# A change to a kernel

A Trainium2 kernel in Tile for eight cores. Each change is traced through the code before it is run; then its result is given, and at the end why.

## The inputs

From the reference program:

~~~python
kernel_name = 'mk_seq_postln_d1_jaxref_r8_615207'
_drawn_inputs = setup_float32
def setup_float32(seed: int=0):
    np.random.seed(seed)
    _w = jnp.asarray
    def _L0_attn_setup():
        import jax, jax.numpy as jnp
        import numpy as np
        from jax import lax
        D_MODEL = 128
        N_HEADS = 8
        D_HEAD = 64
        D_INNER = N_HEADS * D_HEAD
        B, T = (4, 512)
        LN_EPS = 1e-05
        NORM_EPS = 1e-12
        key = jax.random.key(0)
        ks = jax.random.split(key, 6)
        s_proj = (2.0 / (D_MODEL + D_INNER)) ** 0.5
        x = jax.random.normal(ks[0], (B, T, D_MODEL), jnp.float32)
        Wq = jax.random.normal(ks[1], (D_MODEL, D_INNER), jnp.float32) * s_proj
        Wk = jax.random.normal(ks[2], (D_MODEL, D_INNER), jnp.float32) * s_proj
        Wv = jax.random.normal(ks[3], (D_MODEL, D_INNER), jnp.float32) * s_proj
        Wa = jax.random.normal(ks[4], (D_MODEL, D_INNER), jnp.float32) * s_proj
        ba = jnp.full((D_INNER,), 3.0, jnp.float32)
        Wo = jax.random.normal(ks[5], (D_INNER, D_MODEL), jnp.float32) * s_proj
        gamma = jnp.ones((D_MODEL,), jnp.float32)
        beta = jnp.zeros((D_MODEL,), jnp.float32)
        return {'x': x, 'Wq': Wq, 'Wk': Wk, 'Wv': Wv, 'Wa': Wa, 'ba': ba, 'Wo': Wo, 'gamma': gamma, 'beta': beta}
    _L0_attn_in = _L0_attn_setup()
    def _L0_ffn_setup():
        import jax, jax.numpy as jnp
        import numpy as np
        H = 128
        F = 512
        E = 8
        K = 2
        B, S = (2, 128)
        key = jax.random.key(0)
        k0, k1, k2, k3, k4 = jax.random.split(key, 5)
        s = 0.02
        x = jax.random.normal(k0, (B, S, H), dtype=jnp.float32)
        Wr = jax.random.normal(k1, (E, H), dtype=jnp.float32) * s
        W1 = jax.random.normal(k2, (E, H, F), dtype=jnp.float32) * s
        W3 = jax.random.normal(k3, (E, H, F), dtype=jnp.float32) * s
        W2 = jax.random.normal(k4, (E, F, H), dtype=jnp.float32) * s
        return {'x': x, 'Wr': Wr, 'W1': W1, 'W2': W2, 'W3': W3}
    _L0_ffn_in = _L0_ffn_setup()
    _d = {'L0_attn_x': _L0_attn_in['x'], 'L0_attn_Wq': _L0_attn_in['Wq'], 'L0_attn_Wk': _L0_attn_in['Wk'], 'L0_attn_Wv': _L0_attn_in['Wv'], 'L0_attn_Wa': _L0_attn_in['Wa'], 'L0_attn_ba': _L0_attn_in['ba'], 'L0_attn_Wo': _L0_attn_in['Wo'], 'L0_attn_gamma': _L0_attn_in['gamma'], 'L0_attn_beta': _L0_attn_in['beta'], 'L0_ffn_Wr': _L0_ffn_in['Wr'], 'L0_ffn_W1': _L0_ffn_in['W1'], 'L0_ffn_W2': _L0_ffn_in['W2'], 'L0_ffn_W3': _L0_ffn_in['W3']}
    _x0 = _d['L0_attn_x']
    _d['L0_attn_x'] = jax.random.normal(jax.random.fold_in(jax.random.key(0), 1), (16, 256, 128), dtype=_x0.dtype)
    del _x0
    return _d
def setup_float32(seed=0):
    import zlib
    import numpy as np
    out = dict(_drawn_inputs(seed))
    spreads = {'L0_attn_ba': (3.0, 0.2), 'L0_attn_gamma': (1.0, 0.2), 'L0_attn_beta': (0.0, 0.1)}
    factors = {'L0_ffn_Wr': 7.781, 'L0_ffn_W1': 6.858, 'L0_ffn_W2': 6.834, 'L0_ffn_W3': 6.823}
    for name, (base, spread) in spreads.items():
        noise = np.random.default_rng([zlib.crc32(name.encode()), seed]).standard_normal(out[name].shape)
        drawn = base * np.exp(spread * noise) if base else spread * noise
        out[name] = jnp.asarray(drawn.astype(out[name].dtype))
    for name, factor in factors.items():
        out[name] = (out[name] * factor).astype(out[name].dtype)
    return out
def setup_inputs():
    return {k: jnp.asarray(v).astype(jnp.bfloat16) for k, v in setup_float32(0).items()}
~~~

## The kernel

This version passes the check below.

~~~python
import numpy as np
import concourse.bass as bass
import concourse.tile as tile
from concourse import mybir
F32 = mybir.dt.float32
F32R = mybir.dt.float32r
F16 = mybir.dt.float16
BF = mybir.dt.bfloat16
ALU = mybir.AluOpType
ACTF = mybir.ActivationFunctionType
LN2 = 0.6931471805599453
def input_shard_spec():
    return {"L0_attn_x": (("core_a", "core_b", "hbm"), None, None)}
def _consts():
    p = np.arange(128)[:, None]
    f = np.arange(128)[None, :]
    ident = (p == f).astype(np.float32)
    cmask = (f >= p).astype(np.float32)
    m0 = -(p > f).astype(np.float32)
    m1 = (p <= f).astype(np.float32)
    row0 = np.broadcast_to(p == 0, (128, 128)).astype(np.float32)
    hind = np.stack([(p[:, 0] < 64), (p[:, 0] >= 64)], axis=1).astype(np.float32)
    return np.concatenate([ident, row0, m0, m1, cmask, hind], axis=1)
class _Op:
    __slots__ = ("eng", "cost", "fn", "deps", "new", "use", "prio", "end", "succ", "pad")
class _Plan:
    LAT = {("PE", "PE"): 0.0, ("PE", "ACT"): 0.19, ("PE", "DVE"): 0.19, ("POOL", "POOL"): 0.1}
    def __init__(self):
        self.ops, self.users = [], {}
    def add(self, eng, cost, fn, *deps, new=(), use=(), base=0.0, pad=None):
        o = _Op()
        o.eng, o.cost, o.fn, o.new, o.use, o.prio, o.pad = eng, cost, fn, list(new), list(use), base, pad
        o.deps = [d for d in deps if d is not None]
        o.end, o.succ = None, []
        for d in o.deps:
            d.succ.append(o)
        for t in o.new + o.use:
            self.users.setdefault(t, []).append(o)
        self.ops.append(o)
        return o
    def order(self, nbanks, slack=0.12, start=0.0):
        for o in reversed(self.ops):
            o.prio = o.cost + max([o.prio] + [q.prio + 0.12 for q in o.succ])
        free = {"PE": start, "ACT": start, "DVE": start, "POOL": start}
        bank_at = [0.0] * nbanks
        holder = [None] * nbanks
        where, todo, out = {}, list(self.ops), []
        while todo:
            for k in range(nbanks):
                t = holder[k]
                if t is not None and all(u.end is not None for u in self.users[t]):
                    bank_at[k], holder[k] = max(u.end for u in self.users[t]) + 0.12, None
            avail = sorted((bank_at[k], k) for k in range(nbanks) if holder[k] is None)
            cand = []
            for o in todo:
                if any(d.end is None for d in o.deps):
                    continue
                late = o.pad is not None and o.pad[0] == "h"
                ok = [a for a in avail if late or a[1] != nbanks - 1]
                if len(o.new) > len(ok):
                    continue
                est = max([free[o.eng]] + [d.end + self.LAT.get((d.eng, o.eng), 0.14) for d in o.deps])
                if o.new:
                    est = max(est, ok[len(o.new) - 1][0])
                cand.append((est, o, ok))
            best = {}
            for est, o, _ in cand:
                best[o.eng] = min(best.get(o.eng, 1e9), est)
            eng = min(best, key=best.get)
            est, o, ok = max((c for c in cand if c[1].eng == eng and c[0] <= best[eng] + slack), key=lambda c: (c[1].prio, -c[0]))
            gap = est - free[eng]
            for n, t in enumerate(o.new):
                k = ok[n][1]
                where[t], holder[k] = k, t
            free[eng] = o.end = est + o.cost
            todo.remove(o)
            out.append((est, len(out), o, gap))
        out.sort(key=lambda r: (r[0], r[1]))
        return out, where
def kernel(tc, ins, outs):
    nc = tc.nc
    out = outs[0]
    x = ins["L0_attn_x"]
    V, S, G, T, Y = nc.vector, nc.scalar, nc.gpsimd, nc.tensor, nc.sync
    c16n = _consts()
    import ml_dtypes
    c16d = nc.inline_tensor(c16n.astype(ml_dtypes.bfloat16))
    with (
        tc.sbuf_pool(name="const", bufs=1) as cp,
        tc.sbuf_pool(name="work", bufs=1) as wp,
        tc.sbuf_pool(name="rot", bufs=6) as rp,
        tc.psum_pool(name="ps", bufs=1) as pp,
    ):
        xt = wp.tile([128, 4, 128], BF, name="xt")
        for b in range(2):
            Y.dma_start(out=xt[:, 2 * b:2 * b + 2, :], in_=x[b, :, :].rearrange("(p c) d -> p c d", c=2))
        c16 = cp.tile([128, 642], BF, name="c16")
        S.dma_start(out=c16[:], in_=c16d[:, :])
        gb = cp.tile([128, 2], BF, name="gb")
        Y.dma_start(out=gb[:, 0:1], in_=ins["L0_attn_gamma"][:].rearrange("(p o) -> p o", o=1))
        Y.dma_start(out=gb[:, 1:2], in_=ins["L0_attn_beta"][:].rearrange("(p o) -> p o", o=1))
        ba = cp.tile([128, 512], BF, name="ba")
        V.memset(ba[:].bitcast(mybir.dt.uint32), 0)
        Y.dma_start(out=ba[0:1, :], in_=ins["L0_attn_ba"][:].rearrange("(o f) -> o f", o=1))
        wr = cp.tile([8, 128], BF, name="wr")
        Y.dma_start(out=wr[:], in_=ins["L0_ffn_Wr"][:, :])
        wts = {}
        for n in ("Wa", "Wk", "Wv", "Wq"):
            wts[n] = cp.tile([128, 512], F32R, name=n)
            G.dma_start(out=wts[n][:], in_=ins["L0_attn_" + n][:, :])
        wa, wk, wq, wv = (wts[n] for n in ("Wa", "Wk", "Wq", "Wv"))
        wo = cp.tile([128, 4, 128], F32R, name="wo")
        last = G.dma_start(out=wo[:], in_=ins["L0_attn_Wo"][:, :].rearrange("(i p) d -> p i d", p=128))
        w1 = cp.tile([128, 8, 512], BF, name="w1")
        w3 = cp.tile([128, 8, 512], BF, name="w3")
        w2 = cp.tile([128, 8, 4, 128], BF, name="w2")
        with tc.issue_after(last.ins):
            for h in range(2):
                e2 = slice(4 * h, 4 * h + 4)
                G.dma_start(out=w1[:, e2, :], in_=ins["L0_ffn_W1"][e2, :, :].rearrange("e p f -> p e f"))
                G.dma_start(out=w3[:, e2, :], in_=ins["L0_ffn_W3"][e2, :, :].rearrange("e p f -> p e f"))
                G.dma_start(out=w2[:, e2, :, :], in_=ins["L0_ffn_W2"][e2, :, :].rearrange("e (p c) d -> p e c d", c=4))
        identb, row0 = c16[:, 0:128], c16[:, 128:256]
        cmask = c16[:, 512:640]
        hind = c16[:, 640:642]
        idf = cp.tile([128, 128], F32, name="idf")
        V.tensor_copy(idf[:], identb)
        identf = idf[:]
        eps = cp.tile([128, 1], F32, name="eps")
        V.memset(eps[:], 1e-5)
        c8 = cp.tile([128, 1], F32, name="c8")
        V.memset(c8[:], 8.0 * LN2)
        zt = cp.tile([128, 512], BF, name="zt")
        V.memset(zt[:].bitcast(mybir.dt.uint32), 0)
        mcum = cp.tile([128, 2, 128], F16, name="mcum")
        V.tensor_copy(mcum[:].rearrange("p a b -> p (a b)"), c16[:, 256:512])
        gbf = cp.tile([128, 2], F32, name="gbf")
        V.tensor_copy(gbf[:], gb[:])
        wrT = cp.tile([128, 8], BF, name="wrT")
        id16 = cp.tile([128, 128], F16, name="id16")
        V.tensor_copy(id16[:], identb)
        vz = []
        for b in range(2):
            t = wp.tile([128, 2, 4, 4, 64], F32R, name=f"vz{b}")
            (V if b == 0 else G).memset(t[:, :, :, 1:3, :].bitcast(F32), 0.0)
            vz.append(t)
        every = wp.tile([128, 2, 8, 256], BF, name="every")
        mine = [wp.tile([128, 256], BF, name=f"mine{b}") for b in range(2)]
        plan = _Plan()
        add = plan.add
        ps, sb = {}, {}
        PE, ACT, DVE, POOL = "PE", "ACT", "DVE", "POOL"
        def tile(name, shape, dt=F32, pool=None):
            sb[name] = (pool or wp).tile(shape, dt, name=name)
            return sb[name]
        def pv(name, n, pat=None, **k):
            ap = ps[name][:, 0:n]
            return ap.rearrange(pat, **k) if pat else ap
        cm = cmask.rearrange("p (o f) -> p o f", o=1).broadcast_to([128, 2, 128])
        expset = []
        def newton(y, v, t, src, dep, eng, e, cost):
            d = add(eng, cost, lambda: e.tensor_scalar(v[:], src, 1e-5, None, ALU.add), dep)
            d = add(eng, cost, lambda: e.tensor_scalar(y[:].bitcast(mybir.dt.int32), v[:].bitcast(mybir.dt.int32), -0.5, 1597463007.0, ALU.mult, ALU.add), d)
            for _ in range(3):
                d = add(eng, cost, lambda: e.tensor_tensor(t[:], y[:], y[:], ALU.mult), d)
                d = add(eng, cost, lambda: e.tensor_tensor(t[:], t[:], v[:], ALU.mult), d)
                d = add(eng, cost, lambda: e.tensor_scalar(t[:], t[:], -0.5, 1.5, ALU.mult, ALU.add), d)
                d = add(eng, cost, lambda: e.tensor_tensor(y[:], y[:], t[:], ALU.mult), d)
            return d
        def stats(tag, src, dep, how, use=()):
            st, mv, rs = tile("st" + tag, [128, 2, 6]), tile("mv" + tag, [128, 2, 2]), tile("rs" + tag, [128, 2])
            ag = []
            for j in range(2):
                d = add(DVE, 0.2, lambda j=j: V.bn_stats(st[:, j, :], src(j)), dep, use=use)
                ag.append(add(DVE, 0.08, lambda j=j: V.bn_aggr(mv[:, j, :], st[:, j, :]), d))
            if how == "pool":
                nv, nt = tile("nv" + tag, [128, 2]), tile("nt" + tag, [128, 2])
                a = add(POOL, 0.05, lambda: None, *ag)
                return mv, rs, newton(rs, nv, nt, mv[:, :, 1], a, POOL, G, 0.2)
            d = add(ACT, 0.19, lambda: S.activation(rs[:], mv[:, :, 1], ACTF.Ln, bias=eps[:]), *ag, how)
            d = add(ACT, 0.1, lambda: S.activation(rs[:], rs[:], ACTF.Exp, scale=-0.5), d)
            return mv, rs, d
        R = [dict() for _ in range(2)]
        tab6 = add(ACT, 1.28, lambda: S.preload_act_table_set("natural_log_exp_and_others"))
        def attention(b):
            r = R[b]
            x_b = xt[:, 2 * b:2 * b + 2, :]
            mv, rs, d = stats(f"a{b}", lambda j: x_b[:, j, :], None, tab6)
            expset.append(d)
            xh = tile(f"xh{b}", [128, 2, 128])
            xhT, xnT = f"xhT{b}", tile(f"xnT{b}", [128, 256], F32R)
            tr = []
            for j in range(2):
                q = add(DVE, 0.26, lambda j=j: V.tensor_scalar(xh[:, j, :], x_b[:, j, :], mv[:, j, 0:1], rs[:, j:j + 1], ALU.subtract, ALU.mult), d)
                tr.append(add(PE, 0.15, lambda j=j: T.transpose(pv(xhT, 256)[:, 128 * j:128 * (j + 1)], xh[:, j, :], identf), q,
                              new=[xhT] if j == 0 else [], use=[xhT] if j else []))
            xn = add(DVE, 0.45, lambda: V.tensor_scalar(xnT[:].rearrange("p (q j) -> p j q", j=2), pv(xhT, 256, "p (j q) -> p j q", j=2),
                                                        gbf[:, 0:1], gbf[:, 1:2], ALU.mult, ALU.add), *tr, use=[xhT])
            sp = tile(f"sp{b}", [128, 2, 512], F16)
            spd = []
            for j in range(2):
                zt_ = f"z{b}{j}"
                u = tile(f"u{b}{j}", [128, 512])
                def zmm(j=j, zt_=zt_):
                    T.matmul(pv(zt_, 512), row0, ba[:], start=True, stop=False)
                    T.matmul(pv(zt_, 512), xnT[:, 128 * j:128 * (j + 1)], wa[:], start=False, stop=True)
                z = add(PE, 0.53, zmm, xn, new=[zt_])
                uu = add(ACT, 0.48, lambda u=u, zt_=zt_: S.activation(u[:], pv(zt_, 512), ACTF.Exp, scale=-1.0), z, tab6, use=[zt_])
                spd.append(add(ACT, 0.52, lambda u=u, j=j: S.activation(sp[:, j, :], u[:], ACTF.Ln, bias=1.0), uu))
            expset.extend(spd)
            kh, qh = tile(f"kh{b}", [128, 4, 256], F32R), tile(f"qh{b}", [128, 4, 256], F32R)
            ssn = f"ss{b}"
            hat, ssd = [], []
            for ip in range(2):
                isl = slice(2 * ip, 2 * ip + 2)
                Pn, kn, qn = f"P{b}{ip}", f"k{b}{ip}", f"q{b}{ip}"
                em, ep = tile(f"em{b}{ip}", [128, 2, 256]), tile(f"ep{b}{ip}", [128, 2, 256])
                ksq = tile(f"ksq{b}{ip}", [128, 2, 256], BF)
                def pmm(ip=ip, Pn=Pn):
                    for k in range(2):
                        i = 2 * ip + k
                        for j in range(2):
                            T.matmul(pv(Pn, 512)[:, 256 * k + 128 * j:256 * k + 128 * (j + 1)], sp[:, j, 128 * i:128 * (i + 1)], mcum[:, j, :], start=True, stop=True)
                def kqmm(w, n, ip=ip):
                    for k in range(2):
                        i = 2 * ip + k
                        T.matmul(pv(n, 512)[:, 256 * k:256 * (k + 1)], w[:, 128 * i:128 * (i + 1)], xnT[:], start=True, stop=True)
                P = add(PE, 0.3, pmm, *spd, new=[Pn], pad=Pn)
                e1 = add(ACT, 0.48, lambda em=em, Pn=Pn: S.activation(em[:].rearrange("p a b -> p (a b)"), pv(Pn, 512), ACTF.Exp), P, use=[Pn])
                e2 = add(ACT, 0.48, lambda ep=ep, Pn=Pn: S.activation(ep[:].rearrange("p a b -> p (a b)"), pv(Pn, 512), ACTF.Exp, scale=-1.0), P, use=[Pn])
                expset.extend([e1, e2])
                K = add(PE, 0.27, lambda kn=kn, ip=ip: kqmm(wk, kn, ip), P, new=[kn], pad=kn)
                Q = add(PE, 0.27, lambda qn=qn, ip=ip: kqmm(wq, qn, ip), P, e1, new=[qn], pad=qn)
                sq = add(ACT, 0.48, lambda ksq=ksq, kn=kn: S.activation(ksq[:].rearrange("p a b -> p (a b)"), pv(kn, 512), ACTF.Square), K, use=[kn])
                hk = add(DVE, 0.6, lambda isl=isl, kn=kn, em=em: V.tensor_tensor(kh[:, isl, :], pv(kn, 512, "p (a b) -> p a b", a=2), em[:], ALU.mult), K, e1, use=[kn])
                hq = add(DVE, 0.6, lambda isl=isl, qn=qn, ep=ep: V.tensor_tensor(qh[:, isl, :], pv(qn, 512, "p (a b) -> p a b", a=2), ep[:], ALU.mult), Q, e2, use=[qn])
                hat.append((hk, hq))
                def ssmm(ip=ip, ksq=ksq):
                    for k in range(2):
                        i = 2 * ip + k
                        for j in range(2):
                            T.matmul(pv(ssn, 16)[:, 8 * j + 2 * i:8 * j + 2 * i + 2], ksq[:, k, 128 * j:128 * (j + 1)], hind, start=True, stop=True)
                ssd.append(add(PE, 0.1, ssmm, sq, new=[ssn] if ip == 0 else [], use=[ssn] if ip else []))
            rn = tile(f"rn{b}", [128, 2, 8])
            d = add(DVE, 0.08, lambda: V.tensor_scalar(rn[:].rearrange("p a b -> p (a b)"), pv(ssn, 16), 1e-24, None, ALU.max), *ssd, use=[ssn])
            d = add(ACT, 0.11, lambda: S.activation(rn[:], rn[:], ACTF.Ln, scale=65536.0), d)
            rnd = add(ACT, 0.2, lambda: S.activation(rn[:], rn[:], ACTF.Exp, scale=-0.5, bias=c8[:]), d)
            expset.append(rnd)
            vzd = []
            for j in range(2):
                vn = f"v{b}{j}"
                m = add(PE, 0.27, lambda j=j, vn=vn: T.matmul(pv(vn, 512), xnT[:, 128 * j:128 * (j + 1)], wv[:], start=True, stop=True), xn, ssd[1], new=[vn], pad=vn)
                vzd.append(add(DVE, 0.6, lambda j=j, vn=vn: V.tensor_tensor(
                    vz[b][:, j, :, ::3, :], pv(vn, 512, "p (i two d) -> p i two d", i=4, two=2),
                    rn[:, j, :].rearrange("p (i two o) -> p i two o", two=2, o=1).broadcast_to([128, 4, 2, 64]), ALU.mult), m, rnd, use=[vn]))
            at = tile(f"at{b}", [128, 4, 2, 3, 128], F32R)
            oT = tile(f"oT{b}", [128, 4, 256], F32R)
            ypn = f"yp{b}"
            last = []
            for i in range(4):
                hk, hq = hat[i // 2]
                sn = [f"s{b}{i}{par}" for par in range(2)]
                def smm(i=i, sn=sn):
                    for par in range(2):
                        rows = slice(64 * par, 64 * par + 64)
                        T.matmul(pv(sn[par], 256), kh[rows, i, 0:128], qh[rows, i, :], start=True, stop=True)
                    for par in range(2):
                        rows = slice(64 * par, 64 * par + 64)
                        T.matmul(ps[sn[par]][:, 256:384], kh[rows, i, 128:256], qh[rows, i, 128:256], start=True, stop=True)
                s = add(PE, 0.4, smm, hk, hq, new=sn, pad=sn[0])
                ad = []
                for par in range(2):
                    ad.append(add(ACT, 0.16, lambda i=i, par=par, sn=sn: S.activation(at[:, i, par, 1, :], ps[sn[par]][:, 128:256], ACTF.Copy), s, use=[sn[par]]))
                    ad.append(add(DVE, 0.34, lambda i=i, par=par, sn=sn: V.tensor_tensor(
                        at[:, i, par, 0::2, :], pv(sn[par], 384, "p (a b) -> p a b", a=3)[:, 0::2, :], cm, ALU.mult), s, use=[sn[par]]))
                on = f"o{b}{i}"
                def avmm(i=i, on=on):
                    for par in range(2):
                        T.matmul(pv(on, 256), vz[b][:, 0, i, 2 * par:2 * par + 2, :].rearrange("p a b -> p (a b)"),
                                 at[:, i, par, 0:2, :].rearrange("p a b -> p (a b)"), start=(par == 0), stop=False, skip_group_check=True)
                    for par in range(2):
                        T.matmul(ps[on][:, 128:256], vz[b][:, 1, i, 2 * par:2 * par + 2, :].rearrange("p a b -> p (a b)"),
                                 at[:, i, par, 2, :], start=False, stop=True, skip_group_check=True)
                a = add(PE, 0.53, avmm, *ad, *vzd, new=[on], pad=on)
                o = add(ACT, 0.27, lambda i=i, on=on: S.activation(oT[:, i, :], pv(on, 256), ACTF.Copy), a, use=[on])
                def proj(i=i):
                    for j in range(2):
                        T.matmul(pv(ypn, 256)[:, 128 * j:128 * (j + 1)], oT[:, i, j::2], wo[:, i, :],
                                 start=(i == 0 and j == 0), stop=(i == 3), skip_group_check=True)
                last = [add(PE, 0.27, proj, o, *last, new=[ypn] if i == 0 else [], use=[ypn] if i else [])]
            y = tile(f"y{b}", [128, 2, 128])
            r["y"] = y
            r["yd"] = add(DVE, 0.34, lambda: V.scalar_tensor_tensor(y[:], x_b, 2.0, pv(ypn, 256, "p (a b) -> p a b", a=2), ALU.mult, ALU.add), *last, use=[ypn])
        def norm1(b):
            r = R[b]
            y = r["y"]
            mv, rs, d = stats(f"b{b}", lambda j: y[:, j, :], r["yd"], tab6 if b == 0 else "pool")
            if b == 0:
                expset.append(d)
            r.update(mv=mv, rs=rs, rsd=d)
        def router(b, tab):
            r = R[b]
            y, mv, rs, d = r["y"], r["mv"], r["rs"], r["rsd"]
            x1 = tile(f"x1{b}", [128, 2, 128])
            xpn = f"xp{b}"
            x1d, tr = [], []
            for j in range(2):
                x1d.append(add(DVE, 0.26, lambda j=j: V.tensor_scalar(x1[:, j, :], y[:, j, :], mv[:, j, 0:1], rs[:, j:j + 1], ALU.subtract, ALU.mult), d))
                tr.append(add(PE, 0.2, lambda j=j: T.transpose(pv(xpn, 256)[:, 128 * j:128 * (j + 1)], x1[:, j, :], identf), x1d[j],
                              new=[xpn] if j == 0 else [], use=[xpn] if j else []))
            xhi, xlo = tile(f"xhi{b}", [128, 256], BF), tile(f"xlo{b}", [128, 256], BF)
            x16 = tile(f"x16{b}", [128, 2, 128], F16)
            hi = add(ACT, 0.27, lambda: S.activation(xhi[:], pv(xpn, 256), ACTF.Copy), *tr, use=[xpn])
            lo = add(DVE, 0.34, lambda: V.tensor_tensor(xlo[:], pv(xpn, 256), xhi[:], ALU.subtract), hi, use=[xpn])
            h16 = add(ACT, 0.31, lambda: S.activation(x16[:], x1[:], ACTF.Copy), *x1d)
            lgn, yan = f"lg{b}", f"ya{b}"
            prev, yad = [], None
            for part, pd in ((xhi, hi), (xlo, lo)):
                def lmm(part=part):
                    for j in range(2):
                        T.matmul(pv(lgn, 16)[:, 8 * j:8 * j + 8], part[:, 128 * j:128 * (j + 1)], wrT[:],
                                 start=(part is xhi and j == 0), stop=part is xlo, skip_group_check=True)
                def rmm(part=part):
                    for j in range(2):
                        T.matmul(pv(yan, 256)[:, 128 * j:128 * (j + 1)], part[:, 128 * j:128 * (j + 1)], identb,
                                 start=(part is xhi and j == 0), stop=False, skip_group_check=True)
                prev = [add(PE, 0.06, lmm, pd, *prev, new=[lgn] if part is xhi else [], use=[lgn] if part is xlo else [])]
                yad = add(PE, 0.15, rmm, pd, yad, new=[yan] if part is xhi else [], use=[yan] if part is xlo else [])
            lg = lambda: pv(lgn, 16, "p (j e) -> p j e", j=2)
            m8, th = tile(f"m8{b}", [128, 2, 8]), tile(f"th{b}", [128, 2, 1])
            g1, g2, ww = tile(f"g1{b}", [128, 2, 8]), tile(f"g2{b}", [128, 2, 8]), tile(f"ww{b}", [128, 2, 8])
            md = [add(DVE, 0.08, lambda j=j: V.max(m8[:, j, :], lg()[:, j, :]), *prev, use=[lgn]) for j in range(2)]
            d = add(DVE, 0.07, lambda: V.tensor_tensor(th[:], m8[:, :, 0:1], m8[:, :, 1:2], ALU.subtract), *md)
            thd = add(ACT, 0.1, lambda: S.activation(th[:], th[:], ACTF.Tanh, scale=0.5), d, tab)
            d2 = add(DVE, 0.09, lambda: V.tensor_tensor(g2[:], lg(), m8[:, :, 1:2].broadcast_to([128, 2, 8]), ALU.is_ge), *md, use=[lgn])
            d1 = add(DVE, 0.09, lambda: V.tensor_tensor(g1[:], lg(), m8[:, :, 0:1].broadcast_to([128, 2, 8]), ALU.is_ge), *md, use=[lgn])
            d2 = add(DVE, 0.08, lambda: V.tensor_scalar(g2[:], g2[:], 0.5, None, ALU.mult), d2)
            d1 = add(DVE, 0.09, lambda: V.tensor_tensor(g1[:], g1[:], g2[:], ALU.subtract), d1, d2)
            wd = [add(DVE, 0.14, lambda j=j: V.scalar_tensor_tensor(ww[:, j, :], g1[:, j, :], th[:, j, :], g2[:, j, :], ALU.mult, ALU.add), thd, d1) for j in range(2)]
            dg = tile(f"dg{b}", [128, 8, 2, 128], F16)
            xw = tile(f"xw{b}", [128, 8, 256], BF)
            xwd = []
            for q in range(4):
                esl = slice(2 * q, 2 * q + 2)
                dd = []
                if b == 0 and q == 0:
                    for k in range(2):
                        for j in range(2):
                            dd.append(add(DVE, 0.16, lambda k=k, j=j: V.tensor_scalar(dg[:, k, j, :], id16[:], ww[:, j, k:k + 1], None, ALU.mult), *wd))
                else:
                    for k in range(2):
                        dd.append(add(POOL, 0.6, lambda e=2 * q + k: G.tensor_tensor(
                            dg[:, e, :, :], id16[:].rearrange("p (o q) -> p o q", o=1).broadcast_to([128, 2, 128]),
                            ww[:, :, e:e + 1].broadcast_to([128, 2, 128]), ALU.mult), *wd))
                wn = f"w{b}{q}"
                def wmm(q=q, wn=wn):
                    for k in range(2):
                        for j in range(2):
                            T.matmul(pv(wn, 512)[:, 256 * k + 128 * j:256 * k + 128 * (j + 1)], x16[:, j, :], dg[:, 2 * q + k, j, :], start=True, stop=True)
                w = add(PE, 0.3, wmm, *dd, h16, new=[wn], pad=wn)
                xwd.append(add(ACT, 0.48, lambda esl=esl, wn=wn: S.activation(xw[:, esl, :], pv(wn, 512, "p (a b) -> p a b", a=2), ACTF.Copy), w, use=[wn]))
            r.update(xhi=xhi, xw=xw, hi=hi, xwd=xwd, yad=yad, yan=yan)
        silus, muls = [], []
        def moe(b, tab):
            r = R[b]
            xhi, xw, yan = r["xhi"], r["xw"], r["yan"]
            prev, pg, ph3 = r["yad"], None, None
            for un in range(16):
                e, c2 = un // 2, un % 2
                n1, n3 = f"h1{b}{un}", f"h3{b}{un}"
                box = {}
                def hmm_(w, n, x, e=e, c2=c2):
                    for k in range(2):
                        T.matmul(pv(n, 512)[:, 256 * k:256 * (k + 1)], w[:, e, 2 * c2 + k::4], x, start=True, stop=True)
                def silu(n1=n1, box=box):
                    box["g"] = rp.tile([128, 512], BF, name="g")
                    S.activation(box["g"][:], pv(n1, 512), ACTF.Silu)
                def mul(n3=n3, box=box):
                    box["hm"] = rp.tile([128, 512], BF, name="hm")
                    V.tensor_tensor(box["hm"][:], pv(n3, 512), box["g"][:], ALU.mult)
                def w2mm(e=e, c2=c2, box=box):
                    for k in range(2):
                        c = 2 * c2 + k
                        for j in range(2):
                            T.matmul(pv(yan, 256)[:, 128 * j:128 * (j + 1)], box["hm"][:, 256 * k + 128 * j:256 * k + 128 * (j + 1)], w2[:, e, c, :],
                                     start=False, stop=(e == 7 and c == 3), skip_group_check=True)
                a1 = add(PE, 0.27, lambda n1=n1, f=hmm_: f(w1, n1, xhi[:]), r["hi"], muls[-4] if len(muls) > 3 else None, new=[n1], pad=n1)
                g = add(ACT, 0.48, silu, a1, tab, pg, use=[n1])
                silus.append(g)
                a3 = add(PE, 0.27, lambda n3=n3, f=hmm_, e=e: f(w3, n3, xw[:, e, :]), r["xwd"][e // 2], a1, new=[n3], pad=n3)
                m = add(DVE, 0.6, mul, g, a3, ph3, use=[n3])
                muls.append(m)
                prev = add(PE, 0.27, w2mm, m, prev, use=[yan])
                pg, ph3 = g, m
            r["yd2"] = prev
        def norm2(b, how):
            r = R[b]
            yan = r["yan"]
            mv, rs, d = stats(f"c{b}", lambda j: pv(yan, 256)[:, 128 * j:128 * (j + 1)], r["yd2"], how, use=[yan])
            for j in range(2):
                add(DVE, 0.26, lambda j=j: V.tensor_scalar(mine[b][:, 128 * j:128 * (j + 1)], pv(yan, 256)[:, 128 * j:128 * (j + 1)],
                                                          mv[:, j, 0:1], rs[:, j:j + 1], ALU.subtract, ALU.mult), d, use=[yan], base=5.0 if b == 0 else 0.0)
        def wrt():
            T.transpose(ps["wrt"][:].bitcast(BF)[:, 0:8], wr[:], c16[0:8, 0:8])
        wd0 = add(PE, 0.1, wrt, new=["wrt"])
        add(DVE, 0.07, lambda: V.tensor_copy(wrT[:], ps["wrt"][:].bitcast(BF)[:, 0:8]), wd0, use=["wrt"], base=30.0)
        attention(0)
        attention(1)
        norm1(0)
        tab18 = add(ACT, 1.28, lambda: S.preload_act_table_set("silu_and_others"), *expset)
        norm1(1)
        router(0, tab18)
        router(1, tab18)
        moe(0, tab18)
        moe(1, tab18)
        norm2(0, "pool")
        tab6b = add(ACT, 1.28, lambda: S.preload_act_table_set("natural_log_exp_and_others"), *silus)
        norm2(1, tab6b)
        order, where = plan.order(8)
        eng = {mybir.EngineType.PE, mybir.EngineType.Activation, mybir.EngineType.DVE}
        with tc.manual_schedule(engines=eng):
            warm = pp.tile([128, 512], F32, name="warm", tag="bank7")
            spare = True
            def busy(n):
                for _ in range(n):
                    T.matmul(warm[:], zt[:, 0:128], zt[:], start=True, stop=True)
            busy(11)
            for est, _, o, gap in order:
                for t in o.new:
                    spare = spare and where[t] != 7
                    ps[t] = pp.tile([128, 512], F32, name=t, tag=f"bank{where[t]}")
                if o.eng == PE and spare and est > 6.0:
                    busy(int(gap / 0.24))
                o.fn()
        for b in range(2):
            ev = every[:, b, :, :]
            with tc.collective(replica_groups=[list(range(8))], shared_outs=[ev], sems=1) as cc:
                (recv,) = cc.sems
                cc.remote_dma_broadcast_einops(ev, mine[b][:], remote_sem=recv, repeat="R p f -> S p R f")
                cc.wait_inc(recv, 16, acquire=[ev])
            Y.dma_start(out=out[:, :, :].rearrange("(r b) (p j) d -> b p r (j d)", b=2, j=2)[b], in_=ev)
~~~

## The check

Each version is built for the chip and then run in the instruction-level simulator with its race detector on. The run must end, and the outputs must be finite and agree with the reference within bounds. A version can fail by a data race, a semaphore race, a deadlock, NaN or inf, wrong values, a read of memory that it has not written, or a refusal by the build. The simulator fills memory that was never written with NaN and refuses most reads of bytes that still belong to an earlier tile. Tile gives a tile its slot at its first write; tiles of one tag take their slots in the order in which the code first writes them, while other ready work may be reordered; a deadlock over slots is found when the kernel is built.

## Change 1, to the kernel above

~~~diff
--- before.py
+++ after.py
@@ -38,7 +38,7 @@
             self.users.setdefault(t, []).append(o)
         self.ops.append(o)
         return o
-    def order(self, nbanks, slack=0.12, start=0.0):
+    def order(self, nbanks, slack=0.3, start=0.0):
         for o in reversed(self.ops):
             o.prio = o.cost + max([o.prio] + [q.prio + 0.12 for q in o.succ])
         free = {"PE": start, "ACT": start, "DVE": start, "POOL": start}
@@ -198,15 +198,20 @@
                                                         gbf[:, 0:1], gbf[:, 1:2], ALU.mult, ALU.add), *tr, use=[xhT])
             sp = tile(f"sp{b}", [128, 2, 512], F16)
             spd = []
-            for j in range(2):
-                zt_ = f"z{b}{j}"
-                u = tile(f"u{b}{j}", [128, 512])
-                def zmm(j=j, zt_=zt_):
-                    T.matmul(pv(zt_, 512), row0, ba[:], start=True, stop=False)
-                    T.matmul(pv(zt_, 512), xnT[:, 128 * j:128 * (j + 1)], wa[:], start=False, stop=True)
-                z = add(PE, 0.53, zmm, xn, new=[zt_])
-                uu = add(ACT, 0.48, lambda u=u, zt_=zt_: S.activation(u[:], pv(zt_, 512), ACTF.Exp, scale=-1.0), z, tab6, use=[zt_])
-                spd.append(add(ACT, 0.52, lambda u=u, j=j: S.activation(sp[:, j, :], u[:], ACTF.Ln, bias=1.0), uu))
+            for ip in range(2):
+                zn = f"z{b}{ip}"
+                u = tile(f"u{b}{ip}", [128, 512])
+                cs = slice(256 * ip, 256 * ip + 256)
+                def zb(cs=cs, zn=zn):
+                    T.matmul(pv(zn, 256), row0, ba[:, cs], start=True, stop=False, skip_group_check=True)
+                    T.matmul(ps[zn][:, 256:512], row0, ba[:, cs], start=False, stop=False, skip_group_check=True)
+                def zmm(cs=cs, zn=zn):
+                    for j in range(2):
+                        T.matmul(ps[zn][:, 256 * j:256 * j + 256], xnT[:, 128 * j:128 * (j + 1)], wa[:, cs], start=False, stop=True, skip_group_check=True)
+                z = add(PE, 0.25, zb, tr[0], new=[zn])
+                z = add(PE, 0.25, zmm, xn, z, use=[zn])
+                uu = add(ACT, 0.48, lambda u=u, zn=zn: S.activation(u[:], pv(zn, 512), ACTF.Exp, scale=-1.0), z, tab6, use=[zn])
+                spd.append(add(ACT, 0.52, lambda u=u, cs=cs: S.activation(sp[:, :, cs], u[:].rearrange("p (j c) -> p j c", j=2), ACTF.Ln, bias=1.0), uu))
             expset.extend(spd)
             kh, qh = tile(f"kh{b}", [128, 4, 256], F32R), tile(f"qh{b}", [128, 4, 256], F32R)
             ssn = f"ss{b}"
@@ -225,7 +230,7 @@
                     for k in range(2):
                         i = 2 * ip + k
                         T.matmul(pv(n, 512)[:, 256 * k:256 * (k + 1)], w[:, 128 * i:128 * (i + 1)], xnT[:], start=True, stop=True)
-                P = add(PE, 0.3, pmm, *spd, new=[Pn], pad=Pn)
+                P = add(PE, 0.3, pmm, spd[ip], new=[Pn], pad=Pn)
                 e1 = add(ACT, 0.48, lambda em=em, Pn=Pn: S.activation(em[:].rearrange("p a b -> p (a b)"), pv(Pn, 512), ACTF.Exp), P, use=[Pn])
                 e2 = add(ACT, 0.48, lambda ep=ep, Pn=Pn: S.activation(ep[:].rearrange("p a b -> p (a b)"), pv(Pn, 512), ACTF.Exp, scale=-1.0), P, use=[Pn])
                 expset.extend([e1, e2])
@@ -402,10 +407,10 @@
                                                           mv[:, j, 0:1], rs[:, j:j + 1], ALU.subtract, ALU.mult), d, use=[yan], base=5.0 if b == 0 else 0.0)
         def wrt():
             T.transpose(ps["wrt"][:].bitcast(BF)[:, 0:8], wr[:], c16[0:8, 0:8])
-        wd0 = add(PE, 0.1, wrt, new=["wrt"])
-        add(DVE, 0.07, lambda: V.tensor_copy(wrT[:], ps["wrt"][:].bitcast(BF)[:, 0:8]), wd0, use=["wrt"], base=30.0)
         attention(0)
         attention(1)
+        wd0 = add(PE, 0.1, wrt, expset[-1], new=["wrt"])
+        add(DVE, 0.07, lambda: V.tensor_copy(wrT[:], ps["wrt"][:].bitcast(BF)[:, 0:8]), wd0, use=["wrt"], base=18.0)
         norm1(0)
         tab18 = add(ACT, 1.28, lambda: S.preload_act_table_set("silu_and_others"), *expset)
         norm1(1)
~~~

### Trace

1. Hunks in order.
 (a) `order(..., slack=0.3)` alters only how the planner picks among ready operations.
 (b) The z block loops over `ip` instead of `j`. Its bank `z{b}{ip}` now holds both token halves of 256 inner columns, the bias is split into `zb`, and the views of `u` and `sp` in the Ln activation change shape.
 (c) `P` waits on `spd[ip]` instead of all of `spd`.
 (d) The `wrt` transpose and the copy into `wrT` move after `attention(1)`, depend on `expset[-1]`, and take `base=18.0`.

2. Hunk (a): can a different choice break a PSUM slot? `est` is raised to `ok[len(o.new) - 1][0]`, the largest availability of the banks taken. A bank returns only when `all(u.end is not None for u in self.users[t])`, at the last end plus 0.12. Emission is sorted by `est`, so every user of the old tile is emitted before the new tile's first writer on any engine. Slack cannot reverse this.

3. Can the planner run out of candidates (empty `best`)? The new holder is `zb`, which takes a bank after `tr[0]`, while `xhT` is still held. At worst `xhT0`, `z00`, `z01`, `xhT1`, `z10` and `z11` hold six of the seven banks open to operations whose pad does not start with "h". Each drains without another bank: `tr[1]` uses `xhT`, `xn` reads it, `zmm` uses `zn`, and `uu` frees it. `wrt` holds one bank until its copy, which needs none. No cycle appears.

4. Hunk (b), written bits. For b=0, ip=0, `cs` is 0:256. The first `zb` matmul has `start=True` on columns 0:256. By the Trainium skill's PSUM page this clears the bits of the whole 2 KiB bank over the quadrants written, then overwrites columns 0:256. The second has `start=False` on 256:512, where the bits are clear, so it overwrites. Both halves now hold the bias with bits set.
 `zmm` then adds j=0 into 0:256 and j=1 into 256:512, both `start=False`. Operations planned between `zb` and `zmm` write other banks, since `zn` is held. The four matmuls are all on TensorE, whose matmuls complete in program order by the tensor page. The sum is right.

5. Bias value: `row0` is one on partition 0 only, so out[m, n] = ba[0, n]. For ip=1, `ba[:, 256:512]` meets `wa[:, 256:512]`. Both have 256 columns and the output has 256 fp32 in one bank. The lower rows of `ba` are zeroed by memset. `skip_group_check=True` stands on all four.

6. `u` is [128, 512] with index 256*j + c. `u[:].rearrange("p (j c) -> p j c", j=2)` is [128, 2, 256], and `sp[:, :, cs]` is [128, 2, 256]. Thus token half j, channel 256*ip + c, goes where the old code put it. Two trips cover all 512 channels.

7. Hunk (c): `pmm` reads `sp[:, j, 128 * i:128 * (i + 1)]` for i = 2*ip + k. For ip=0 that is channels 0 to 255, for ip=1 256 to 511, exactly `cs` of the same ip, for both j. `spd[ip]` is the only writer. `expset.extend(spd)` still covers both.

8. Hunk (d): `expset[-1]` after `attention(1)` is its last append, `rnd` of b=1, so the dependency exists in the graph without a cycle. The operand forms of `wrt` are unchanged, and `wr` is loaded long before.

9. Who reads `wrT`? `lmm` in `router`, with dependencies `pd, *prev` only. The planner knows no edge from the copy to `lmm`. If the copy's `est` came after `lmm`'s, `lmm` would be emitted reading a tile nobody has written. Formerly the transpose had no predecessor and sat near time zero; now only timing protects it.

10. Estimate of that timing. `lmm` of b=0 follows `rs` of norm1(0), then `x1` (two DVE operations of 0.26), two transposes, and `hi` on ACT. `tab18` also waits on that `rs` and on every `expset` member, including rnd of b=1. It probably takes ACT for 1.28 first. `lmm` therefore comes about 1.5 to 2 µs after that `rs`.

11. When is rnd of b=1? It gates `tab18`, so its priority includes the whole MoE chain (about 32 units of 0.72), near 30. It competes on equal terms with attention(0)'s tail, which also needs eight masks, four projections, `y` and statistics. It likely ends before or near `rs` of b=0.

12. Can `wrt` and its copy starve afterwards? `wrt` costs 0.1 on PE, which has gaps large enough for `busy` filling, so it should go quickly when a bank is free. The copy has priority about 18, below attention(1)'s `vzd` (1.2 µs in all) and masks (0.34 each), with priorities in the twenties. DVE could prefer these while they are ready within 0.3. They in turn wait on PE results and on two banks per `s`, and DVE gaps of more than 0.3 are plausible during the serial stretch of `y`, statistics and `rs`. The full list schedule cannot be replayed on paper, so this remains open.

13. Correction to the weight of step 12: even if `hi` runs before `tab18`, it is still about 1.2 µs after `rs`, and the copy needs only 0.07 µs of DVE in the whole span since rnd of b=1. Once `wrt` has run, starvation would need higher-priority DVE work with no gap of more than 0.3.

14. Neighbours: the `tab18` operands are unchanged. The copy is a DVE read of PSUM as bf16, which the PSUM page allows. `spare` logic for bank 7 is untouched, since `wrt`, having no "h" pad, cannot take bank 7.

15. Weighing: the z rewrite is exact, with its bits closed by `start=True` on the first `zb` matmul. The riskiest access is `lmm` reading `wrT`, guarded by planned time only. If it goes wrong, the failure is a read of unwritten memory. The forecast is a pass, with that as the main alternative.

Verdict before the run: it passes the check (chance of passing: 66 in 100).

### Result

The version deadlocked.

~~~text
concourse.bass_interp.DeadlockException: Deadlock detected!
Tile hm_722 (needed by I-723, InstTensorTensor from kernel.py::385) is waiting for a slot of tag 'hm' (without tag= or offset=, a tile's tag is its name) of pool 'rot' (bufs=6); all of that tag's slots are held by hm_632, hm_655, hm_667, hm_679, hm_692, hm_706.
Tile h3010_747 (needed by I-748, InstMatmult from kernel.py::379) is waiting for a slot of tag 'bank2' of pool 'ps' (bufs=1); all of that tag's slots are held by h306_682.
If the tiles on a line above must be live at the same time, raise bufs= for their tag or give some of them another tag.
Core 0, ins I-735, InstTensorTensor from kernel.py::385 deadlocked waiting for instruction I-723, InstTensorTensor from kernel.py::385 to start in instruction I-735
Core 0, ins I-746, InstTensorScalarPtr from kernel.py::313 deadlocked waiting for instruction I-735, InstTensorTensor from kernel.py::385 to start in instruction I-746
Core 0, ins I-749, InstMatmult from kernel.py::379 deadlocked waiting for instruction I-748, InstMatmult from kernel.py::379 to start in instruction I-749
Core 0, ins I-750, InstTensorScalarPtr from kernel.py::313 deadlocked waiting for instruction I-746, InstTensorScalarPtr from kernel.py::313 to start in instruction I-750
Core 0, ins I-752, InstMatmult from kernel.py::314 deadlocked waiting for instruction I-746, InstTensorScalarPtr from kernel.py::313 to complete in instruction I-752
Core 0, ins I-752, InstMatmult from kernel.py::314 deadlocked waiting for instruction I-749, InstMatmult from kernel.py::379 to start in instruction I-752
Core 0, ins I-753, InstTensorCopy from kernel.py::413 deadlocked waiting for instruction I-750, InstTensorScalarPtr from kernel.py::313 to start in instruction I-753
Core 0, ins I-755, InstTensorTensor from kernel.py::385 deadlocked waiting for instruction I-753, InstTensorCopy from kernel.py::413 to start in instruction I-755
[cut]
~~~

## Trying a fix

The message, cut after I-755, shows six `hm` tiles held, `hm_722` waiting, and h3010 (b=0, unit 10) waiting on TensorE for bank2. That bank's h306 is freed only by unit 6's `mul`, likely I-723, which needs an `hm` slot. Slots are freed by `w2mm`, queued behind I-748. `order` models banks but not the six `rot` slots: `muls[-4]` does not bound `w2mm`. `slack=0.3` likely let higher-priority `h` matmuls overtake it. Each `mul` must depend on `w2mm` six units back; `g` is bounded by `muls[-4]`. Raising `bufs` would only move the limit.

Line 413, the `wrT` copy (I-753), follows unit 6's `mul`, though `lmm` precedes all muls through `xwd`. Step 9's missing edge is therefore also real; `lmm` needs it.

~~~diff
--- before.py
+++ after.py
@@ -330,5 +330,5 @@
                         T.matmul(pv(yan, 256)[:, 128 * j:128 * (j + 1)], part[:, 128 * j:128 * (j + 1)], identb,
                                  start=(part is xhi and j == 0), stop=False, skip_group_check=True)
-                prev = [add(PE, 0.06, lmm, pd, *prev, new=[lgn] if part is xhi else [], use=[lgn] if part is xlo else [])]
+                prev = [add(PE, 0.06, lmm, pd, wrd, *prev, new=[lgn] if part is xhi else [], use=[lgn] if part is xlo else [])]
                 yad = add(PE, 0.15, rmm, pd, yad, new=[yan] if part is xhi else [], use=[yan] if part is xlo else [])
             lg = lambda: pv(lgn, 16, "p (j e) -> p j e", j=2)
@@ -366,5 +366,5 @@
                 xwd.append(add(ACT, 0.48, lambda esl=esl, wn=wn: S.activation(xw[:, esl, :], pv(wn, 512, "p (a b) -> p a b", a=2), ACTF.Copy), w, use=[wn]))
             r.update(xhi=xhi, xw=xw, hi=hi, xwd=xwd, yad=yad, yan=yan)
-        silus, muls = [], []
+        silus, muls, downs = [], [], []
         def moe(b, tab):
             r = R[b]
@@ -394,7 +394,8 @@
                 silus.append(g)
                 a3 = add(PE, 0.27, lambda n3=n3, f=hmm_, e=e: f(w3, n3, xw[:, e, :]), r["xwd"][e // 2], a1, new=[n3], pad=n3)
-                m = add(DVE, 0.6, mul, g, a3, ph3, use=[n3])
+                m = add(DVE, 0.6, mul, g, a3, ph3, downs[-6] if len(downs) > 5 else None, use=[n3])
                 muls.append(m)
                 prev = add(PE, 0.27, w2mm, m, prev, use=[yan])
+                downs.append(prev)
                 pg, ph3 = g, m
             r["yd2"] = prev
@@ -411,5 +412,5 @@
         attention(1)
         wd0 = add(PE, 0.1, wrt, expset[-1], new=["wrt"])
-        add(DVE, 0.07, lambda: V.tensor_copy(wrT[:], ps["wrt"][:].bitcast(BF)[:, 0:8]), wd0, use=["wrt"], base=18.0)
+        wrd = add(DVE, 0.07, lambda: V.tensor_copy(wrT[:], ps["wrt"][:].bitcast(BF)[:, 0:8]), wd0, use=["wrt"], base=18.0)
         norm1(0)
         tab18 = add(ACT, 1.28, lambda: S.preload_act_table_set("silu_and_others"), *expset)
~~~

With both edges, every `mul` is emitted after the `w2mm` six units earlier, so at most six `hm` tiles are live, also across the two batches, and `lmm` follows the write of `wrT`. Both edges point backwards, so the graph stays acyclic. `w2mm` takes no new bank, so the planner should not run dry. Priorities and bank choices shift, which could expose another unmodelled order; that risk looks small. Chance of passing: 86 in 100.

The patched version passed the check.

The run confirms both edges together; neither was tested alone, `slack=0.3` as trigger stays unproven, and the patched version was not run on a chip. It cures the fault, keeping the change. Corrections: "only move the limit": 32 slots would cover every `mul`, if SBUF had room for them, which was not tried. "precedes all muls": this holds for router 0's `lmm`, as batch 1's first units wait on `muls[-4]` of batch 0; router 1's `lmm` need precede only b=1's.

## Why change 1 failed

The rule is the one given under the check: a tile gets its slot at its first write; and inside this `manual_schedule` a write on PE, Activation or DVE, the engines it lists, keeps its planned place. A plan is safe only if its order on each engine, together with the dependencies, contradicts no order that the slots impose. The planner's `new=` and `use=` book PSUM banks, so a slot of `rot` is covered only by an edge. Before the change, only the planned order protected the `hm` slots.

The second fault has a similar rule: a read is ordered after a write only if the write is emitted first. Before the change the `wrt` transpose had no predecessor and its copy had `base=30.0`, so the copy came early by plan, without an edge to `lmm`.

On a chip. The build stops while the instructions are being ordered, so no program exists and nothing reaches a chip.

The trace in hindsight. Steps 2 and 3 hold for the PSUM banks, but they tested the plan against those alone. No step visited `rot`, so the forecast of a pass in step 15 was wrong. The printed code would have shown it: `mul` had no edge from an earlier `w2mm`.

Step 9 saw a real second fault, which step 13 talked down and step 15 kept only as the alternative. The late place of the copy that step 12 feared did come about; step 12 weighed it against attention's DVE work only, though the early `mul` operations of the MoE also outrank a priority of about 18. What the early read would have reported is not run. The patched version does not have this fault, since `lmm` now names `wrd`. Steps 4 to 7, on the z block, hold.

To carry over. When a change alters how a hand-written planner orders work, list every rotating tag written under that order, and check that the emitted order puts the last reader of a slot before the write that reuses it; an edge in the plan guarantees this whatever the planner picks. Do the same for every read that the plan guards by timing alone.
